# Graph attention layer followed by a graph convolution layer over an adjacency

A Trainium2 kernel in Tile, and a series of changes to it. Each change is traced through the code, then its result is given.

The kernel walks the 3328 padded nodes in 26 blocks of 128 rows. For each block `load` brings in the adjacency rows, and the generator `prep` turns nonzero columns into integer codes with the Vector engine, picks codes by repeated `max` and `match_replace`, and builds offsets for 64 regular slots and up to 40 extras per row. `gather` then fetches table rows by indirect DMA into the four `pg` buffers and into `ge`, while the own row of each node is taken by a direct load. TensorE, VectorE and ScalarE turn them into attention scores and weighted sums in PSUM, and `close` finishes each half block of 64 rows. Tracked dependencies between tiles and slots order the engines, the generators interleave the blocks in code order, and `flag` records any row whose nonzeros were not all found.

## The inputs

The reference program's inputs, by name, type and shape:

~~~text
x: float32 [3327, 128]
adj: float32 [3327, 3327]
L0_gnn_w1: float32 [4, 128, 128]
L0_gnn_w2: float32 [4, 128, 128]
L0_gnn_a: float32 [4, 128]
L0_gnn_Wlin: float32 [4, 128, 128]
L0_gnn_w: float32 [512, 128]
L1_gnn_W: float32 [128, 128]
L1_gnn_b: float32 [128]
~~~

## The kernel

This version passes the check below. Parts that the changes do not touch are left out, as marked.

~~~python
from contextlib import ExitStack
import concourse.bass as bass
import concourse.tile as tile
from concourse import mybir
from concourse.bass import ds
from concourse.masks import make_identity
from concourse._compat import with_exitstack
F32 = mybir.dt.float32
AF = mybir.ActivationFunctionType
OP = mybir.AluOpType
AX = mybir.AxisListType
PSUM = bass.MemoryType.PSUM
P = 128
SLOPE = 0.01
CAP = 8.0
EPS = 1e-5
BANK = 512
def _inv_sqrt(nc, pool, out, v):
    shape = list(v.shape)
    root = pool.tile(shape, F32, name="is_root")
    nc.scalar.activation(root, v, AF.Sqrt)
    r = pool.tile(shape, F32, name="is_r")
    nc.vector.reciprocal(r, root)
    q = pool.tile(shape, F32, name="is_q")
    nc.vector.tensor_mul(q, r, r)
    nc.vector.tensor_mul(q, q, v)
    nc.vector.tensor_scalar(q, q, -0.5, 1.5, op0=OP.mult, op1=OP.add)
    nc.vector.tensor_mul(out, r, q)
def _norm_relu(nc, pool, out, x):
    _, nb, d = x.shape
    big = [P, nb, d]
    tot = pool.tile([P, nb], F32, name="ln_tot")
    nc.vector.tensor_reduce(tot, x, AX.X, OP.add)
    mean = pool.tile([P, nb], F32, name="ln_mean")
    nc.vector.tensor_scalar(mean, tot, 1.0 / d, None, op0=OP.mult)
    nc.vector.tensor_sub(out, x, mean[:, :, None].to_broadcast(big))
    sq = pool.tile(big, F32, name="ln_sq")
    nc.scalar.activation(sq, out, AF.Square)
    sqs = pool.tile([P, nb], F32, name="ln_sqs")
    nc.vector.tensor_reduce(sqs, sq, AX.X, OP.add)
    var = pool.tile([P, nb], F32, name="ln_var")
    nc.vector.tensor_scalar(var, sqs, 1.0 / d, EPS, op0=OP.mult, op1=OP.add)
    rstd = pool.tile([P, nb], F32, name="ln_rstd")
    _inv_sqrt(nc, pool, rstd, var)
    nc.vector.scalar_tensor_tensor(out, out, 0.0, rstd[:, :, None].to_broadcast(big), op0=OP.max, op1=OP.mult)
from collections import deque
from functools import partial
SLOTS = 32
EXTRA = 40
HALF = 64
OVT = 3
FOUND = 2
ROW = 720
COLS = 709
WIDE = 712
FEAT = 64
PROJ = 197
WORK = 133
def _dense_layer0(tc, nc, x, adj, w1, w2, a, wlin, w, x_sb, ident):
    NP, D = x.shape
    H = w1.shape[0]
    NB = NP // P
    BIG = [P, NB, D]
    parts, at = [], 0
    while at < NP:
        width = 2 * BANK if NP - at > 3 * BANK else NP - at
        parts.append((at, width))
        at += width
    x_v = x.rearrange("(b p) d -> p b d", p=P)
# ... lines 70 to 72 left out
    with ExitStack() as l0:
        res = l0.enter_context(tc.tile_pool(name="d_res", bufs=1))
        h_sb = res.tile(BIG, F32, name="d_h")
        hT = res.tile([P, NP], F32, name="d_hT")
        x2T = res.tile([P, H, NP], F32, name="d_x2T")
        w1_sb = res.tile([P, H, D], F32, name="d_w1")
        wlinT = res.tile([P, H, D], F32, name="d_wlinT")
        w_sb = res.tile([P, H, D], F32, name="d_w")
        aT = res.tile([P, H], F32, name="d_aT")
        lin = res.tile([P, H, P], F32, name="d_lin")
        sel = res.tile([P, H, 63], F32, name="d_sel")
        nc.scalar.dma_start(w1_sb, w1.rearrange("h k d -> k h d"))
        nc.scalar.dma_start(w_sb, w.rearrange("(h k) d -> k h d", k=P))
        with tc.tile_pool(name="d_pre", bufs=1) as pre, tc.tile_pool(
            name="d_pre_ps", bufs=4, space=PSUM
        ) as pre_ps:
            w2_sb = pre.tile([P, H, D], F32, name="d_w2")
            nc.scalar.dma_start(w2_sb, w2.rearrange("h k d -> k h d"))
            wlin_sb = pre.tile([P, H, D], F32, name="d_wlin")
            nc.scalar.dma_start(wlin_sb, wlin.rearrange("h o d -> o h d"))
            a_sb = pre.tile([H, D], F32, name="d_a")
            nc.scalar.dma_start(a_sb, a)
            pt = pre_ps.tile([P, H, P], F32, name="d_pre_t")
# ... lines 96 to 98 left out
            pt = pre_ps.tile([P, H, P], F32, name="d_pre_t")
# ... lines 100 to 105 left out
            for b0 in range(0, NB, 4):
                n = min(4, NB - b0)
                pt = pre_ps.tile([P, 4, P], F32, name="d_pre_t")
# ... lines 109 to 111 left out
                for h in range(H):
                    px = pre_ps.tile([P, BANK], F32, name="d_pre_x")
                    nc.tensor.matmul(px[:, :n * P], w2_sb[:, h, :], hT[:, b0 * P:(b0 + n) * P], start=True, stop=True)
                    nc.scalar.copy(x2T[:, h, b0 * P:(b0 + n) * P], px[:, :n * P])
        blk = l0.enter_context(tc.tile_pool(name="d_blk", bufs=1))
        rpool = l0.enter_context(tc.tile_pool(name="d_rpool", bufs=4))
        spool = l0.enter_context(tc.tile_pool(name="d_spool", bufs=2))
        tpool = l0.enter_context(tc.tile_pool(name="d_tpool", bufs=2))
        ps_sc = l0.enter_context(tc.tile_pool(name="d_ps_sc", bufs=2, space=PSUM))
        ps_tr = l0.enter_context(tc.tile_pool(name="d_ps_tr", bufs=1, space=PSUM))
        ps_acc = l0.enter_context(tc.tile_pool(name="d_ps_acc", bufs=1, space=PSUM))
        x_flat = x_sb.rearrange("p b d -> p (b d)")
        with tc.For_i(0, NB, 1) as ib:
            adjb = blk.tile([P, NP], F32, name="d_adjb")
            nc.sync.dma_start(adjb, adj[ds(ib * P, P), :])
            hTb = blk.tile([P, P], F32, name="d_hTb")
            nc.vector.tensor_copy(hTb, hT[:, ds(ib * P, P)])
            pu = ps_tr.tile([P, H, P], F32, name="d_tr")
            for h in range(H):
                nc.tensor.matmul(pu[:, h, :], w1_sb[:, h, :], hTb, start=True, stop=True)
            x1T = blk.tile([P, H, P], F32, name="d_x1T")
            nc.vector.tensor_copy(x1T, pu)
            pp = ps_acc.tile([P, P], F32, name="d_acc")
            for h in range(H):
                nc.tensor.matmul(pp[:, h:h + 1], x1T[:, h, :], aT[:, h:h + 1], start=True, stop=True)
            bias = blk.tile([P, H], F32, name="d_bias")
            nc.vector.tensor_scalar(bias, pp[:, :H], SLOPE / CAP, None, op0=OP.mult)
            outT = blk.tile([P, H, P], F32, name="d_outT")
            for h in range(H):
                s = spool.tile([P, NP], F32, name="d_s")
                for c0, width in parts:
                    chunks = [(o, min(BANK, width - o)) for o in range(0, width, BANK)]
                    ps = ps_sc.tile([P, 3, BANK], F32, name="d_ps")
                    for c, (o, n) in enumerate(chunks):
                        nc.tensor.matmul(ps[:, c, :n], lin[:, h, :], x2T[:, h, c0 + o:c0 + o + n], start=True, stop=False)
                    for m in range(32):
                        rs = []
                        for g in range(4):
                            r = rpool.tile([P, 3 * BANK - 256], F32, name="d_r")
# ... lines 151 to 170 left out
                tot = tpool.tile([P, 1], F32, name="d_tot")
                nc.vector.scalar_tensor_tensor(s, s, 1.0, adjb, op0=OP.mult, op1=OP.mult, accum_out=tot)
                inv = tpool.tile([P, 1], F32, name="d_inv")
                nc.vector.reciprocal(inv, tot)
                pa = ps_acc.tile([P, P], F32, name="d_acc")
                for j0 in range(0, NB, 4):
                    n = min(4, NB - j0)
                    pt = ps_tr.tile([P, 4, P], F32, name="d_tr")
                    for k in range(n):
                        nc.tensor.transpose(pt[:, k, :], s[:, (j0 + k) * P:(j0 + k + 1) * P], ident)
                    sT = tpool.tile([P, 4, P], F32, name="d_sT")
# ... lines 182 to 184 left out
                aggT = tpool.tile([P, P], F32, name="d_aggT")
                nc.vector.tensor_copy(aggT, pa)
                po = ps_tr.tile([P, 4, P], F32, name="d_tr")
                nc.tensor.matmul(po[:, 0, :], aggT, wlinT[:, h, :], start=True, stop=True)
                o1 = tpool.tile([P, P], F32, name="d_o1")
                nc.vector.tensor_scalar(o1, po[:, 0, :], inv, None, op0=OP.mult)
                o2 = tpool.tile([P, P], F32, name="d_o2")
                nc.vector.scalar_tensor_tensor(o2, o1, SLOPE, o1, op0=OP.mult, op1=OP.max)
                pq = ps_tr.tile([P, 4, P], F32, name="d_tr")
                nc.tensor.transpose(pq[:, 0, :], o2, ident)
                nc.vector.tensor_copy(outT[:, h, :], pq[:, 0, :])
            py = ps_acc.tile([P, P], F32, name="d_acc")
# ... lines 197 to 199 left out
def _sparse_layers(tc, nc, x, adj, w1, w2, a, wlin, w, gw, gb, gb_sb, gwT, x_sb, dinv, flag, ident, out):
    NP, D = x.shape
    H = w1.shape[0]
    NB = NP // P
    BIG = [P, NB, D]
    SEG = NP // 64
    NT = 32
    NG = 9
    WT = 8
    NW = NT // WT
    LATE = 1
    with ExitStack() as l0:
        res = l0.enter_context(tc.tile_pool(name="res", bufs=1))
        dram = l0.enter_context(tc.tile_pool(name="dram", bufs=1, space=bass.MemoryType.DRAM))
        tables = [dram.tile([NP + 1, ROW], F32, name=f"table{k}") for k in range(2)]
        hT_d = dram.tile([P, NP], F32, name="hT_d")
        xn_d = dram.tile([NP, D], F32, name="xn_d")
        part1_d = dram.tile([D, NP], F32, name="part1_d")
        part2_d = dram.tile([D, NP], F32, name="part2_d")
        NS = -(-NB // 4)
        AT_d = dram.tile([NS * NP, 4 * P], F32, name="AT_d")
        w1_sb = res.tile([P, H, D], F32, name="w1_sb")
        wlinT = res.tile([P, H, D], F32, name="wlinT")
        w_sb = res.tile([P, H, D], F32, name="w_sb")
        sel = res.tile([P, H, 63], F32, name="sel")
        p_all = res.tile([P, NB, 2 * H], F32, name="p_all")
        code = res.tile([P, NP], mybir.dt.uint16, name="code")
        epos = res.tile([P, 2 * OVT], F32, name="epos")
        tmask = res.tile([P, 16], F32, name="tmask")
        modsel = res.tile([P, P], F32, name="modsel")
        qmask = res.tile([P, 8], F32, name="qmask")
        hoff = res.tile([P, 2], F32, name="hoff")
        lower = res.tile([P, P], F32, name="lower")
        first = res.tile([P, 16], F32, name="first")
        rowid = res.tile([P, 1], F32, name="rowid")
        own = res.tile([P, 2, P], F32, name="own")
        pa = l0.enter_context(tc.tile_pool(name="pa", bufs=1))
        pb = l0.enter_context(tc.tile_pool(name="pb", bufs=2))
        pat = l0.enter_context(tc.tile_pool(name="pat", bufs=3))
        ph = l0.enter_context(tc.tile_pool(name="ph", bufs=2))
        pr = l0.enter_context(tc.tile_pool(name="pr", bufs=2))
        pv = l0.enter_context(tc.tile_pool(name="pv", bufs=1))
        pe_ = l0.enter_context(tc.tile_pool(name="pe", bufs=1))
        ps_tr = l0.enter_context(tc.tile_pool(name="ps_tr", bufs=2, space=PSUM))
        ps_z = l0.enter_context(tc.tile_pool(name="ps_z", bufs=2, space=PSUM))
        ps_s = l0.enter_context(tc.tile_pool(name="ps_s", bufs=1, space=PSUM))
        ps_a = l0.enter_context(tc.tile_pool(name="ps_a", bufs=1, space=PSUM))
        ones = pv.tile([P, D], F32, name="xn")
        nc.vector.memset(ones, 1.0)
        nc.vector.memset(flag, 0.0)
        nc.gpsimd.iota(code, [[-1, NP]], base=NP, channel_multiplier=0, allow_small_or_imprecise_dtypes=True)
        nc.gpsimd.iota(epos, [[-P, 2 * OVT]], base=2 * NP, channel_multiplier=-1, allow_small_or_imprecise_dtypes=True)
        nc.gpsimd.iota(first, [[0, 2], [16, 4], [0, 2]], base=0, channel_multiplier=0, allow_small_or_imprecise_dtypes=True)
        nc.vector.tensor_scalar(first, first, float(NP * ROW), None, op0=OP.add)
        nc.gpsimd.iota(rowid, [[0, 1]], base=0, channel_multiplier=1, allow_small_or_imprecise_dtypes=True)
        nc.vector.tensor_scalar(hoff[:, :1], rowid, float(HALF), float(OVT * P), op0=OP.is_ge, op1=OP.mult)
        nc.vector.tensor_scalar(hoff[:, 1:], hoff[:, :1], float(FOUND * P), None, op0=OP.add)
        nc.vector.memset(own, 0.0)
        nc.vector.tensor_copy(own[:, :, :HALF], ident.rearrange("p (c e) -> p c e", c=2))
        nc.vector.tensor_scalar(rowid, hoff[:, :1], -HALF / (OVT * P), rowid, op0=OP.mult, op1=OP.add)
        for down in (hoff, rowid):
            nc.vector.tensor_scalar(down, down, -1.0, float(NP), op0=OP.mult, op1=OP.add)
        nc.gpsimd.affine_select(tmask, ones[:, :16], [[-8, 16]], OP.is_ge, 0.0, base=0, channel_multiplier=1)
        nc.gpsimd.affine_select(tmask, tmask, [[8, 16]], OP.is_ge, 0.0, base=7, channel_multiplier=-1)
        nc.gpsimd.affine_select(qmask, ones[:, :8], [[-16, 8]], OP.is_ge, 0.0, base=0, channel_multiplier=1)
        nc.gpsimd.affine_select(qmask, qmask, [[16, 8]], OP.is_ge, 0.0, base=15, channel_multiplier=-1)
        nc.gpsimd.affine_select(lower, ones, [[1, P]], OP.is_gt, 0.0, base=0, channel_multiplier=-1)
        nc.gpsimd.affine_select(lower[:, HALF:], lower[:, HALF:], [[0, HALF]], OP.is_ge, 0.0, base=-HALF, channel_multiplier=1)
        class Blk:
            pass
        def bank():
            return ps_tr.tile([P, 4, P], F32, name="tr").rearrange("p a b -> p (a b)")
        def inv_root(y, v):
            n = v.shape[1]
            yi, vi = y.bitcast(mybir.dt.int32), v.bitcast(mybir.dt.int32)
            nc.vector.tensor_scalar(yi, vi, 1, None, op0=OP.arith_shift_right)
            nc.vector.tensor_scalar(yi, yi, -1.0, float(0x5F3759DF), op0=OP.mult, op1=OP.add)
            yield
            q = pb.tile([P, n], F32, name="q")
            for _ in range(3):
                nc.vector.tensor_mul(q, y, y)
                nc.vector.scalar_tensor_tensor(q, q, -0.5, v, op0=OP.mult, op1=OP.mult)
                nc.vector.scalar_tensor_tensor(y, q, 1.5, y, op0=OP.add, op1=OP.mult)
                yield
        def finished(b):
            return max(0, 4 * (b // 4) - 2)
        def load(b):
            blks[b].adjb = pa.tile([P, NP], F32, name="adjb")
            nc.sync.dma_start(blks[b].adjb, adj[b * P:(b + 1) * P, :])
        def prep(b, k):
            adjb = blks[b].adjb
            csum = pb.tile([P, 6], F32, name="csum")
            sums = [4]
            deg = pb.tile([P, 1], F32, name="deg")
            yield
            def tables_step(j0):
                n = min(4, NB - j0)
                pt = ps_tr.tile([P, 4, P], F32, name="tr")
                for q in range(n):
                    nc.tensor.transpose(pt[:, q, :], adjb[:, (j0 + q) * P:(j0 + q + 1) * P], ident)
                at = pat.tile([P, 4, P], F32, name="at") if b else blks[0].at[j0 // 4 % 4]
                nc.scalar.copy(at[:, :n, :], pt[:, :n, :])
                at0 = (b // 4) * NP
                eng = nc.scalar if b else nc.sync
                eng.dma_start(AT_d[at0 + j0 * P:at0 + (j0 + n) * P, b % 4 * P:b % 4 * P + P].rearrange("(b p) c -> p b c", p=P),
                                  at[:, :n, :])
                js = range(min(n, finished(b) - j0))
                if len(js):
                    known.append(known_step(j0, js, at))
            def known_step(j0, js, at):
# ... lines 310 to 314 left out
                if j0 == 0:
                    k.part1 = pb.tile([P, P], F32, name="part1", bufs=1)
# ... lines 317 to 322 left out
            def known_on():
                known[:] = [f for f in known if next(f, "end") != "end"]
            SOME = 8 + 4 * 32
            cand = pb.tile([P, 2, SOME + 4 * 32], F32, name="cand", bufs=1)
# ... lines 327 to 331 left out
            yield
            codes = None
            part = NP // 4
            for sgm in range(64):
                if sgm % 32 == 0:
                    codes = pa.tile([P, 2, part], mybir.dt.uint16, name="codes")
                    for i in range(2):
                        c0 = (sgm // 16 + i) * part
                        nc.vector.scalar_tensor_tensor(codes[:, i], adjb[:, c0:c0 + part], 0.0, code[:, c0:c0 + part],
                                                       op0=OP.not_equal, op1=OP.mult, accum_out=csum[:, sgm // 16 + i:sgm // 16 + i + 1])
                        lo, hi = max(c0, b * P), min(c0 + part, (b + 1) * P)
                        if lo < hi:
                            diag = pb.tile([P, P], F32, name="diag", bufs=1)[:, :hi - lo]
                            mine = codes[:, i, lo - c0:hi - c0]
                            nc.vector.scalar_tensor_tensor(diag, mine, -1.0, ident[:, lo - b * P:hi - b * P], op0=OP.mult, op1=OP.mult,
                                                           accum_out=csum[:, sums[0]:sums[0] + 1])
                            nc.vector.tensor_tensor(mine, mine, diag, OP.add)
                            sums[0] += 1
                        yield
                c = sgm // 32
                nc.vector.max(cand[:, c, 8:].rearrange("p (r s) -> p r s", s=32)[:, :, sgm % 32],
                              codes.rearrange("p a b -> p (a b)")[:, sgm % 32 * SEG:(sgm % 32 + 1) * SEG])
                if sgm % 32 == 31:
                    nc.vector.max(cand[:, c, :8], cand[:, c, SOME:])
                if sgm % 4 == 3:
                    yield
# ... lines 358 to 368 left out
            if b:
                k.hTb = pb.tile([P, P], F32, name="hTb")
                nc.sync.dma_start(k.hTb, hT_d[:, b * P:(b + 1) * P])
            hTb = k.hTb
            nc.scalar.activation(adjb, adjb, AF.Copy, accum_out=deg)
            if 0 < b < NB - 1:
                load(b + 1)
            lists = pb.tile([P, 64 + 46], F32, name="lists")
            k.lists = lists
            flat = cand[:, :, :SOME]
            def select(r):
                top = lists[:, 8 * r:8 * r + 8]
                nc.vector.max(top, flat)
                yield
                if 8 * r + 8 < 2 * SLOTS + EXTRA:
                    nc.vector.match_replace(out=flat, in_to_replace=top, in_values=flat, imm_value=0.0)
                yield
            for r in range(SLOTS // 4):
                yield from select(r)
            lq = pb.tile([P, 4, 8, 16], F32, name="lq", bufs=1)
            nc.vector.tensor_tensor(lq, modsel.rearrange("p (q s) -> p q s", q=8)[:, None].to_broadcast([P, 4, 8, 16]),
                                    lists[:, :64].rearrange("p (c s) -> p c s", c=4)[:, :, None, :].to_broadcast([P, 4, 8, 16]), OP.mult)
            yield
            yield
            yield
            pm = bank()
            for c in range(4):
                nc.tensor.matmul(pm[:, 16 * c:16 * c + 16], lq[:, c].rearrange("p q s -> p (q s)"), tmask, start=True, stop=True)
            yield
            idx = pb.tile([P, NW, 16], mybir.dt.int32, name="idx")
            nc.vector.scalar_tensor_tensor(idx, pm[:, :64].rearrange("p (c t) -> p c t", c=4), -float(ROW),
                                           first[:, None, :].to_broadcast([P, NW, 16]), op0=OP.mult, op1=OP.add)
            k.idx = idx
            yield
            for r in range(SLOTS // 4, SLOTS // 4 + EXTRA // 8):
                yield from select(r)
            dv = pb.tile([P, 3], F32, name="dv", bufs=4)
            nc.vector.tensor_scalar(dv[:, 1:2], deg, 1.0, 1e-30, op0=OP.add, op1=OP.max)
            nc.vector.tensor_scalar(dv[:, 2:], deg, 1.0, 0.0, op0=OP.add, op1=OP.is_gt)
            k.dv = dv
            yield
            ext = lists[:, 64:]
            some = pb.tile([P, EXTRA], F32, name="some")
            cnt = pb.tile([P, 1], F32, name="cnt")
            nc.vector.tensor_scalar(some, ext[:, :EXTRA], 0.0, None, op0=OP.is_gt, op1=OP.add, accum_out=cnt)
            nc.scalar.copy(ext[:, 41:42], rowid)
            nc.scalar.copy(ext[:, 42:42 + H], p_all[:, b, H:])
            yield
            yield
            pm = bank()
            nc.tensor.matmul(pm[:, :1], lower, cnt, start=True, stop=True)
            yield
            nc.vector.tensor_sub(ext[:, 40:41], hoff[:, :1], pm[:, :1])
            end = pb.tile([P, 1], F32, name="end")
            nc.vector.tensor_sub(end, ext[:, 40:41], cnt)
            yield
            lsum = pb.tile([P, 1], F32, name="lsum")
            nc.vector.tensor_reduce(lsum, lists[:, :64 + EXTRA], AX.X, OP.add)
            miss = pb.tile([P, 1], F32, name="miss")
            nc.vector.tensor_reduce(miss, csum[:, :sums[0]], AX.X, OP.add)
            nc.vector.tensor_tensor(miss, lsum, miss, OP.not_equal)
            nc.vector.tensor_add(flag, flag, miss)
            nc.vector.tensor_tensor(miss, end, hoff[:, 1:], OP.is_lt)
            nc.vector.tensor_add(flag, flag, miss)
            yield
            oi = pb.tile([P, 2 * OVT * P], F32, name="oi")
            places = [t.rearrange("p (c e) -> p c e", c=2)[:, :, :FOUND * P] for t in (oi, code[:, :2 * OVT * P])]
            nc.scalar.copy(oi.rearrange("p (c e) -> p c e", c=2)[:, :, FOUND * P:], own)
            nc.vector.tensor_scalar(places[0], places[1], ext[:, 40:41], None, op0=OP.is_le)
            yield
            nc.vector.scalar_tensor_tensor(places[0], places[1], end, places[0], op0=OP.is_gt, op1=OP.mult)
            k.oi = oi
            yield
            yield
            yield
            pm = bank()
            ex_ps = pm[:, :2 * OVT * 46].rearrange("p (t c) -> p t c", c=46)
            for t in range(2 * OVT):
                nc.tensor.matmul(ex_ps[:, t, :], oi[:, t * P:(t + 1) * P], ext, start=True, stop=True)
            yield
            ex = pb.tile([P, 2 * OVT, 46], F32, name="ex")
            nc.scalar.copy(ex, ex_ps)
            yield
            rel = pb.tile([P, 2 * OVT], F32, name="rel")
            nc.vector.tensor_sub(rel, epos, ex[:, :, 40])
            big = [P, 2 * OVT, EXTRA]
            hit = pb.tile(big, F32, name="lq", bufs=1)
            nc.vector.tensor_tensor(hit, rel[:, :, None].to_broadcast(big), code[:, None, :EXTRA].to_broadcast(big), OP.is_equal)
            yield
            nc.vector.tensor_mul(hit, hit, ex[:, :, :EXTRA])
            hits = pb.tile([P, 2 * OVT], F32, name="hits")
            nc.vector.tensor_reduce(hits, hit, AX.X, OP.add)
            idxo = pb.tile([P, 2, OVT], mybir.dt.int32, name="idxo")
# ... lines 462 to 467 left out
            x1b = pb.tile([P, H * D], F32, name="x1b")
# ... lines 469 to 473 left out
            x1n = pb.tile([P, H, P], F32, name="x1n")
            nc.scalar.activation(x1n, pm[:, :H * P].rearrange("p (h i) -> p h i", h=H), AF.Copy, scale=-1.0)
            pmx = pb.tile([P, 16, H], F32, name="pmx")
# ... lines 477 to 482 left out
            pex = pb.tile([P, 16, H], F32, name="pex")
            nc.scalar.copy(pex, pm[:, :16 * H].rearrange("p (t h) -> p t h", h=H))
            k.x1b, k.x1n, k.pex = x1b, x1n, pex
            yield
        def rows_in():
            state["turn"] += 1
            return pgs[state["turn"] % 4].tile([P, WT, WIDE], F32, name="g")
        def gather(b, hb, w):
            k = blks[b]
            tab = tables[hb].rearrange("r (c u) -> (r c) u", u=1)
            if w == NW:
                if b + hb == 0:
                    state["over"] = pe_.tile([P, OVT, WIDE], F32, name="ge")
                    nc.vector.memset(state["over"][HALF:, FOUND:], 0.0)
                g, n, at = state["over"], FOUND, k.idxo[:, hb]
                rows = b * P + HALF * hb
                nc.sync.dma_start(g[:HALF, FOUND, :COLS], tables[hb][rows:rows + HALF, :COLS])
            else:
                g, n, at = rows_in(), WT, k.idx[:, w, WT * hb:WT * hb + WT]
            def one(t):
                lo = 16 * (t // 2) if w < NW else 0
                return nc.gpsimd.indirect_dma_start(out=g[:, t, lo:COLS], out_offset=None, in_=tab,
                                                    in_offset=bass.IndirectOffsetOnAxis(ap=at[:, t:t + 1], axis=0))
            queue.extend((k, hb, w, partial(one, t)) for t in range(n))
            k.g[hb, w] = g
        def weights(b, hb):
            assert blks[b].turned
            c0 = b % 4 * P + HALF * hb
            nc.sync.dma_start(tables[hb][:NP, :HALF].rearrange("(p r) c -> p r c", p=P),
                              AT_d[b // 4 * NP:(b // 4 + 1) * NP, c0:c0 + HALF].rearrange("(p r) c -> p r c", p=P))
        def stage_z(k, hb, m, slot):
            n = 4 * P if m < 8 else OVT * P
# ... lines 515 to 517 left out
            for hp in range(2):
                z = ps_z.tile([P, 2, BANK], F32, name="z")
                r = pr.tile([P, 2, BANK], F32, name=f"r{hp}")
# ... lines 521 to 539 left out
        def stage_r(k, hb, m, rs):
            n = 4 * P if m < 8 else OVT * P
            at = m % 2
            if at == 0:
                k.s = ps_s.tile([P, BANK], F32, name="s")
            for h in range(H):
                nc.tensor.matmul(k.s[32 * h:32 * h + 32, :n], sel[:, h, 31 - at:63 - at], rs[h // 2][:, h % 2, :n],
                                 start=(at == 0), stop=(at == 1 or m == 8))
        def finish(k, hb, w):
            g, s = k.g.pop((hb, w)), k.s
            nt, nk, nm = (WT, 4, 2) if w < NW else (OVT, OVT, 1)
            ssb = ph.tile([P, BANK], F32, name="ssb", bufs=1)
            nc.scalar.copy(ssb[:, :nk * P], s[:, :nk * P])
            if w < NW:
                wq = pb.tile([P, WT, 8], F32, name="wq")
# ... lines 555 to 558 left out
            pt = ps_tr.tile([P, 4, P], F32, name="tr")
# ... lines 560 to 562 left out
            sc = pb.tile([P, WT, H], F32, name="sc")
# ... lines 564 to 570 left out
            th = pb.tile([P, WT, H], F32, name="th")
            nc.scalar.activation(th[:, :nt], sc[:, :nt], AF.Tanh, scale=1.0 / CAP)
            pe = pb.tile([P, WT, H], F32, name="pe")
# ... lines 574 to 576 left out
            if w == 0:
                k.ag = ps_a.tile([P, 2, 256], F32, name="ag")
            ag = k.ag
            if w < NW:
                wt = pv.tile([P, WT, H, 8], F32, name="wt", bufs=2)
# ... lines 582 to 594 left out
            am = pb.tile([P, OVT, HALF], F32, name="am", bufs=1)
            wo = pv.tile([P, OVT, 8, H, 8], F32, name="wo")
# ... lines 597 to 612 left out
        def close(k, hb):
            ag, b = k.ag, k.b
            yield
            rec = pv.tile([P, 2], F32, name="rec")
# ... lines 617 to 619 left out
            agn = pv.tile([P, 2, D], F32, name="agn")
# ... lines 621 to 625 left out
            pt = ps_tr.tile([P, 4, P], F32, name="tr")
            for u in range(2):
                nc.tensor.transpose(pt[:, u, :], agn[:, u, :], ident)
            if hb == 0:
                k.agT = pv.tile([P, 16, H, 8], F32, name="agT")
# ... lines 631 to 635 left out
            po = ps_tr.tile([P, 4, P], F32, name="tr")
# ... lines 637 to 639 left out
            outT = pv.tile([P, H, P], F32, name="outT")
# ... lines 641 to 646 left out
            py = ps_tr.tile([P, 4, P], F32, name="tr")
# ... lines 648 to 650 left out
            xn = pv.tile([P, D], F32, name="xn")
            st = pb.tile([P, 1], F32, name="st")
# ... lines 653 to 656 left out
            two = pv.tile([P, 2, D], F32, name="agn")
# ... lines 658 to 662 left out
            pt = ps_tr.tile([P, 4, P], F32, name="tr")
# ... lines 664 to 667 left out
            rs = pb.tile([P, 2], F32, name="rs")
            yield from inv_root(rs, k.dv[:, :2])
            nc.vector.tensor_mul(dinv[:, b:b + 1], rs[:, 1:], k.dv[:, 2:])
            ph1 = ps_tr.tile([P, 4, P], F32, name="tr")
# ... lines 672 to 684 left out
        NCODE = 20
        NLIST = 42
        NPREP = 72
        SLOTP = 6 * 2 * NG
        AHEAD = 0.5
# ... lines 690 to 695 left out
        def advance(upto):
            for b in range(NB):
                while done[b] < NPREP and b * NPREP + done[b] < upto:
                    if next(preps[b], "end") == "end":
                        done[b] = NPREP
                    else:
                        done[b] += 1
                        assert done[b] < NPREP
# ... lines 704 to 717 left out
        def allow(kind):
            state[kind] += 1
        def issue():
            queue.popleft()[-1]()
        def trickle():
            while queue:
                issue()
        def arrived(k, hb, w):
            while any(q[0] is k and q[1:3] == (hb, w) for q in queue):
                issue()
        def slot():
            state["slot"] += 1
            t = state["slot"] / SLOTP
            for todo in (tails, ends):
                todo[:] = [f for f in todo if next(f, "end") != "end"]
            advance(NPREP * (1 + t + min(1.0, t) * AHEAD))
            fetch()
            trickle()
            if state["early"] is not None and next(state["early"], "end") == "end":
                state["early"] = None
        PIECE = 11
        PAIR = 2
        BEGUN = 12
        strips = {}
        early = {s: range(finished(4 * s), finished(4 * s) + BEGUN) for s in (1, 2, 3) if finished(4 * s) + BEGUN < NB - 3}
        def columns(v, part):
            at = 0
            while at < len(part):
                s, j = part[at]
                n = 1
                while n < 4 and at + n < len(part) and part[at + n] == (s, j + n):
                    n += 1
                w = min(4, NB - 4 * s) * P
                yield v[:, at:at + n, :w], AT_d[s * NP + j * P:s * NP + (j + n) * P, :w].rearrange("(j p) i -> p j i", p=P)
                at += n
        def strip(part):
            g = rows_in()
            v = g.rearrange("p t c -> p (t c)")[:, :PIECE * 4 * P].rearrange("p (j i) -> p j i", j=PIECE)
            for k, (to, of) in enumerate(columns(v, part)):
                eng = nc.scalar if k % 2 else nc.sync
                eng.dma_start(to, of)
            for at, key in enumerate(part):
                strips[key] = v[:, at]
        def begin():
# ... lines 762 to 765 left out
            thirds = pa.tile([P, NP], F32, name="adjb")[:, :3 * PAIR * BANK].rearrange("p (k j i) -> p k j i", k=3, j=PAIR)
            def bring(k):
                if k < len(pairs):
                    for to, of in columns(thirds[:, k % 3], pairs[k]):
                        nc.sync.dma_start(to, of)
# ... lines 771 to 775 left out
            for i, (s, j) in enumerate(work):
# ... lines 777 to 782 left out
                if j == early[s][-1]:
                    part2 = pv.tile([P, H, P], F32, name="outT").rearrange("p h i -> p (h i)")
# ... lines 785 to 788 left out
        def first_column(s):
            return early[s][-1] + 1 if s in early else finished(4 * s)
        def strip_in(s):
            n = min(4, NB - 4 * s)
            r0 = pr.tile([P, 2, BANK], F32, name="r0").rearrange("p k (b d) -> p k b d", b=4)[:, :, :n]
            r1 = pr.tile([P, 2, BANK], F32, name="r1").rearrange("p k (b d) -> p k b d", b=4)[:, :, :n]
            rows = slice(4 * s * P, (4 * s + n) * P)
            nc.sync.dma_start(r0[:, 0], xn_d[rows, :].rearrange("(b p) d -> p b d", p=P))
            if finished(4 * s):
                nc.sync.dma_start(r1[:, 0], part1_d[:, rows].rearrange("p (b i) -> p b i", b=n))
            if s in early:
                nc.sync.dma_start(r0[:, 1], part2_d[:, rows].rearrange("p (b i) -> p b i", b=n))
            return n, rows, r0, r1
        def strip_out(s, po, n, rows, r0, r1):
# ... lines 803 to 812 left out
            pt = ps_tr.tile([P, 4, P], F32, name="tr")
# ... lines 814 to 824 left out
        def layer1():
            ending, sums, ins = [], {}, {}
            for i, (s, j) in enumerate(work):
# ... lines 828 to 830 left out
                if s not in sums:
                    sums[s] = ps_z.tile([P, 2, BANK], F32, name="z")[:, 0]
# ... lines 833 to 847 left out
        with tc.tile_pool(name="pre", bufs=1) as pre, ExitStack() as images:
            lent = pe_.tile([P, OVT, WIDE], F32, name="ge").rearrange("p t c -> p (t c)")[:, :16 * P]
            blks[0].at = list(lent.rearrange("p (i k c) -> p i k c", i=4, k=4)[:, i] for i in range(4))
            lent = [pr.tile([P, 2, BANK], F32, name=name) for name in ("r0", "r1", "r0", "r1")]
# ... lines 852 to 855 left out
            cens = {lo: pre.tile([P, hi - lo, D], F32, name=f"cen{lo}") for lo, hi in spans if lo != 4}
            cens[4] = lent[0].rearrange("p k (b d) -> p (k b) d", d=D)
            turned = [lent[1][:, i] for i in range(2)]
            room = [images.enter_context(tc.tile_pool(name=f"image{i}", bufs=1)).tile(
# ... lines 860 to 866 left out
            rq3 = pre.tile([P, 8, 16], F32, name="rq3")
            nc.gpsimd.affine_select(rq3, ones[:, :1].to_broadcast([P, 8, 16]), [[-1, 8], [-8, 16]], OP.is_equal, 0.0,
                                    base=0, channel_multiplier=1)
            rq = pre.tile([P, 8], F32, name="rq")
            nc.vector.tensor_reduce(rq, rq3, AX.X, OP.add)
            nc.vector.tensor_copy(modsel.rearrange("p (q s) -> p q s", q=8), rq[:, :, None].to_broadcast([P, 8, 16]))
            mean = pre.tile([P, NB, 2], F32, name="mean")
            wa = pre.tile([P, 3 * H], F32, name="wa")
            zero = pre.tile([1, ROW // 3], F32, name="zero")
# ... lines 876 to 878 left out
            def norm(b0, n):
                st6 = pre.tile([P, n, 6], F32, name=f"st{b0}")
# ... lines 881 to 883 left out
                var = pre.tile([P, n], F32, name=f"var{b0}")
                nc.vector.tensor_scalar(var, mean[:, b0:b0 + n, 1], EPS, None, op0=OP.add)
                neg = pre.tile([P, n], F32, name=f"neg{b0}")
                nc.vector.tensor_scalar(neg, mean[:, b0:b0 + n, 0], -1.0, None, op0=OP.mult)
                rstd = pre.tile([P, n], F32, name=f"rstd{b0}")
# ... lines 889 to 897 left out
            def weights_of_scores():
                nc.vector.tensor_mul(prod, w2_sb, a_bc)
                nc.vector.tensor_reduce(wa[:, :H], prod, AX.X, OP.add)
                nc.vector.tensor_mul(prod, w1_sb, a_bc)
                nc.vector.tensor_reduce(wa[:, H:2 * H], prod, AX.X, OP.add)
                nc.vector.tensor_scalar(wa[:, 2 * H:], wa[:, H:2 * H], SLOPE, None, op0=OP.mult)
                nc.vector.tensor_scalar(wa[:, :H], wa[:, :H], SLOPE, None, op0=OP.mult)
            K = -(-NB // 4)
            imgs, hTs = {}, {}
            def features(i):
                b0, n = 4 * i, min(4, NB - 4 * i)
                img = room[i]
                nc.gpsimd.memset(img[:, :n, P + H:PROJ - FEAT], 1.0)
                nc.gpsimd.memset(img[:, :, COLS - FEAT:], 0.0)
                cen, rstd = normed.pop(b0)
                nc.vector.tensor_mul(img[:, :n, :P], cen, rstd[:, :, None].to_broadcast([P, n, D]))
                imgs[i] = img
            def turn(i):
                b0, n = 4 * i, min(4, NB - 4 * i)
                pt = ps_s.tile([P, BANK], F32, name="s")
                for k in range(n):
                    nc.tensor.transpose(pt[:, k * P:(k + 1) * P], imgs[i][:, k, :P], ident)
                hTs[i] = turned[i % 2]
                nc.scalar.copy(hTs[i][:, :n * P], pt[:, :n * P])
                nc.scalar.dma_start(hT_d[:, b0 * P:(b0 + n) * P], hTs[i][:, :n * P])
            def store(i, t):
                b0, n = 4 * i, min(4, NB - 4 * i)
                nc.sync.dma_start(tables[t][b0 * P:(b0 + n) * P, FEAT:].rearrange("(b p) c -> p b c", p=P), imgs[i][:, :n, :])
            def products(i):
# ... lines 927 to 929 left out
                for k0 in range(0, n, 2):
                    pz = ps_z.tile([P, 2, BANK], F32, name="z")
# ... lines 932 to 935 left out
                px = ps_a.tile([P, 2, 256], F32, name="ag")[:, 0, :12 * H].rearrange("p (k c) -> p k c", k=4)
# ... lines 937 to 945 left out
            a_sb = pre.tile([H, D], F32, name="a_sb")
            nc.sync.dma_start(a_sb, a)
            gw_sb = pre.tile([P, D], F32, name="gw_sb")
# ... lines 949 to 951 left out
            def turn_parameters():
                aT = pre.tile([P, H], F32, name="aT")
                pt = ps_z.tile([P, 2, BANK], F32, name="z")[:, 0].rearrange("p (h i) -> p h i", h=H)
# ... lines 955 to 957 left out
                pt = ps_z.tile([P, 2, BANK], F32, name="z")[:, 0].rearrange("p (h i) -> p h i", h=H)
# ... lines 959 to 964 left out
            with tc.manual_schedule():
                normed = {}
                def norms():
                    lo, hi = spans.pop(0)
                    cen, rstd = norm(lo, hi - lo)
                    for b0 in range(lo, hi, 4):
                        part = slice(b0 - lo, min(b0 + 4, hi) - lo)
                        normed[b0] = cen[:, part], rstd[:, part]
                def ahead(n):
                    while len(made) < min(n, K):
                        made.append(features(len(made)))
# ... lines 976 to 981 left out
                blks[0].hTb = pb.tile([P, P], F32, name="hTb")
# ... lines 983 to 1007 left out
        pgs = [l0.enter_context(tc.tile_pool(name=f"pg{i}", bufs=1)) for i in range(4)]
# ... lines 1009 to 1037 left out
def _dense_layer1(tc, nc, adj, gb_sb, gwT, x_sb, dinv, ident, out):
    NP = adj.shape[0]
    NB = NP // P
    D = gwT.shape[1]
    BIG = [P, NB, D]
    with ExitStack() as l1:
        res = l1.enter_context(tc.tile_pool(name="res1", bufs=1))
        apool = l1.enter_context(tc.tile_pool(name="apool", bufs=3))
        tpool = l1.enter_context(tc.tile_pool(name="tpool1", bufs=4))
        ps_t = l1.enter_context(tc.tile_pool(name="ps_t", bufs=4, space=PSUM))
        ps_o = l1.enter_context(tc.tile_pool(name="ps_o", bufs=2, space=PSUM))
        h1 = res.tile(BIG, F32, name="h1")
        _norm_relu(nc, res, h1, x_sb)
        hw = res.tile(BIG, F32, name="hw")
        for b0 in range(0, NB, 4):
            n = min(4, NB - b0)
            pt = ps_t.tile([P, 4, P], F32, name="pt")
            for k in range(n):
                nc.tensor.transpose(pt[:, k, :], h1[:, b0 + k, :], ident)
            h1T = tpool.tile([P, 4, P], F32, name="tT")
            nc.scalar.copy(h1T[:, :n, :], pt[:, :n, :])
            for k in range(n):
                po = ps_o.tile([P, D], F32, name="po")
# ... lines 1061 to 1063 left out
        for ib in range(NB):
            adjb = apool.tile([P, NP], F32, name="adj1")
            nc.sync.dma_start(adjb, adj[ib * P:(ib + 1) * P, :])
            po = ps_o.tile([P, D], F32, name="po")
            for j0 in range(0, NB, 4):
                n = min(4, NB - j0)
                pt = ps_t.tile([P, 4, P], F32, name="pt")
                for k in range(n):
                    nc.tensor.transpose(pt[:, k, :], adjb[:, (j0 + k) * P:(j0 + k + 1) * P], ident)
                aT1 = tpool.tile([P, 4, P], F32, name="tT")
# ... lines 1074 to 1079 left out
            t = tpool.tile([P, D], F32, name="t")
            nc.vector.tensor_add(t, po, hw[:, ib, :])
            t2 = tpool.tile([P, D], F32, name="t2")
            nc.scalar.activation(t2, t, AF.Relu, scale=dinv[:, ib:ib + 1])
            y = tpool.tile([P, D], F32, name="y")
# ... lines 1085 to 1100 left out
):
    nc = tc.nc
    NP, D = x.shape
    NB = NP // P
    BIG = [P, NB, D]
    const = ctx.enter_context(tc.tile_pool(name="const", bufs=1))
    ident = const.tile([P, P], F32, name="ident")
    make_identity(nc, ident)
    x_sb = const.tile(BIG, F32, name="x_sb")
    dinv = const.tile([P, NB], F32, name="dinv")
    flag = const.tile([P, 1], F32, name="flag")
    gwT = const.tile([P, D], F32, name="gwT")
    gb_sb = const.tile([P, D], F32, name="gb_sb")
    _sparse_layers(tc, nc, x, adj, w1, w2, a, wlin, w, gw, gb, gb_sb, gwT, x_sb, dinv, flag, ident, out)
    with tc.tile_pool(name="chk", bufs=1) as chk, tc.tile_pool(name="chk_ps", bufs=1, space=PSUM) as chk_ps:
        one = chk.tile([P, 1], F32, name="one")
        nc.vector.memset(one, 1.0)
        pf = chk_ps.tile([1, 1], F32, name="chk_f")
        nc.tensor.matmul(pf, flag, one, start=True, stop=True)
        missed = chk.tile([1, 1], mybir.dt.int32, name="missed")
# ... lines 1121 to 1125 left out
_N, _D = 3327, 128
_NPAD = 3328
def kernel(x, adj, L0_gnn_w1, L0_gnn_w2, L0_gnn_a, L0_gnn_Wlin, L0_gnn_w, L1_gnn_W, L1_gnn_b):
# ... lines 1129 to 1144 left out
    for name, v in given.items():
        v = _np.ascontiguousarray(v)
        arrays[f"in_{name}_dram"] = v
        args.append(nc.dram_tensor(f"in_{name}_dram", v.shape, mybir.dt.from_np(v.dtype), kind="ExternalInput").ap())
    args.append(nc.dram_tensor("out_0_dram", (_NPAD, _D), F32, kind="ExternalOutput").ap())
# ... lines 1150 to 1154 left out
~~~

## The check

Each version is built for the chip and then run in the instruction-level simulator with its race detector on. The run must end, and the outputs must be finite and agree with the reference within bounds. A version can fail by a data race (a PSUM bank conflict among them), a semaphore race, a deadlock, NaN or inf, wrong values, a read of memory that it has not written, or a refusal by the build. The simulator fills memory that was never written with NaN and refuses most reads of bytes that still belong to an earlier tile. Tile gives a tile its slot at its first write; tiles of one tag take their slots in the order in which the code first writes them, while other ready work may be reordered; a deadlock over slots is found when the kernel is built.

## Change 1, to the kernel above

~~~diff
--- before.py
+++ after.py
@@ -232,7 +232,6 @@
         lower = res.tile([P, P], F32, name="lower")
         first = res.tile([P, 16], F32, name="first")
         rowid = res.tile([P, 1], F32, name="rowid")
-        own = res.tile([P, 2, P], F32, name="own")
         pa = l0.enter_context(tc.tile_pool(name="pa", bufs=1))
         pb = l0.enter_context(tc.tile_pool(name="pb", bufs=2))
         pat = l0.enter_context(tc.tile_pool(name="pat", bufs=3))
@@ -254,8 +253,6 @@
         nc.gpsimd.iota(rowid, [[0, 1]], base=0, channel_multiplier=1, allow_small_or_imprecise_dtypes=True)
         nc.vector.tensor_scalar(hoff[:, :1], rowid, float(HALF), float(OVT * P), op0=OP.is_ge, op1=OP.mult)
         nc.vector.tensor_scalar(hoff[:, 1:], hoff[:, :1], float(FOUND * P), None, op0=OP.add)
-        nc.vector.memset(own, 0.0)
-        nc.vector.tensor_copy(own[:, :, :HALF], ident.rearrange("p (c e) -> p c e", c=2))
         nc.vector.tensor_scalar(rowid, hoff[:, :1], -HALF / (OVT * P), rowid, op0=OP.mult, op1=OP.add)
         for down in (hoff, rowid):
             nc.vector.tensor_scalar(down, down, -1.0, float(NP), op0=OP.mult, op1=OP.add)
@@ -341,7 +338,7 @@
                                                        op0=OP.not_equal, op1=OP.mult, accum_out=csum[:, sgm // 16 + i:sgm // 16 + i + 1])
                         lo, hi = max(c0, b * P), min(c0 + part, (b + 1) * P)
                         if lo < hi:
-                            diag = pb.tile([P, P], F32, name="diag", bufs=1)[:, :hi - lo]
+                            diag = pb.tile([P, P], F32, name="lq", bufs=1)[:, :hi - lo]
                             mine = codes[:, i, lo - c0:hi - c0]
                             nc.vector.scalar_tensor_tensor(diag, mine, -1.0, ident[:, lo - b * P:hi - b * P], op0=OP.mult, op1=OP.mult,
                                                            accum_out=csum[:, sums[0]:sums[0] + 1])
@@ -433,7 +430,9 @@
             yield
             oi = pb.tile([P, 2 * OVT * P], F32, name="oi")
             places = [t.rearrange("p (c e) -> p c e", c=2)[:, :, :FOUND * P] for t in (oi, code[:, :2 * OVT * P])]
-            nc.scalar.copy(oi.rearrange("p (c e) -> p c e", c=2)[:, :, FOUND * P:], own)
+            own = oi.rearrange("p (c u e) -> p c u e", c=2, e=HALF)[:, :, 2 * FOUND:]
+            for u in range(2):
+                nc.scalar.activation(own[:, :, u], ident.rearrange("p (c e) -> p c e", c=2), AF.Copy, scale=1.0 - u)
             nc.vector.tensor_scalar(places[0], places[1], ext[:, 40:41], None, op0=OP.is_le)
             yield
             nc.vector.scalar_tensor_tensor(places[0], places[1], end, places[0], op0=OP.is_gt, op1=OP.mult)
~~~

The change drops the resident tile `own`, writes the own-row places of `oi` by two scaled copies of `ident`, and gives `diag` the tag `lq`. Two things are to be checked: whether the single `lq` slot is free, in code order, at each first write of `diag`, `lq` and `hit`, and whether the two activations write every own-row column of `oi` with the values `own` held.

In one `prep`, tag `lq` is first written as `diag`, then `lq`, then `hit`. `part` is 832, so blocks 6 and 19 straddle a boundary and use `diag` twice; the others use it once. `diag` is last read by the `tensor_tensor` that follows it, `lq` by four matmuls into `pm`, `hit` by the `tensor_reduce` into `hits`; each read stands before the next first write. `advance` reaches block b + 1 only with `upto` above (b + 1) * 72, when its loop has already driven block b to the end. The slot of 4 * 8 * 16 = 512 floats holds the 128 of `diag` and the 240 of `hit`.

`oi` has 768 columns, viewed as 2 by 6 by 64. `2 * FOUND` leaves pieces 4 and 5, columns 256 to 383 of each half. Pass 0 copies the halves of `ident` with scale 1.0 into piece 4; pass 1 scales finite zeros and ones by 0.0 into piece 5. These are the values `own` held, and `places` writes columns 0 to 255, so the matmuls read only written columns.

Verdict: it passes the check.

Result: the version passed the check.

## Change 2, on top of change 1

~~~diff
--- before.py
+++ after.py
@@ -49,7 +49,6 @@
 EXTRA = 40
 HALF = 64
 OVT = 3
-FOUND = 2
 ROW = 720
 COLS = 709
 WIDE = 712
@@ -252,7 +251,7 @@
         nc.vector.tensor_scalar(first, first, float(NP * ROW), None, op0=OP.add)
         nc.gpsimd.iota(rowid, [[0, 1]], base=0, channel_multiplier=1, allow_small_or_imprecise_dtypes=True)
         nc.vector.tensor_scalar(hoff[:, :1], rowid, float(HALF), float(OVT * P), op0=OP.is_ge, op1=OP.mult)
-        nc.vector.tensor_scalar(hoff[:, 1:], hoff[:, :1], float(FOUND * P), None, op0=OP.add)
+        nc.vector.tensor_scalar(hoff[:, 1:], hoff[:, :1], float(OVT * P), None, op0=OP.add)
         nc.vector.tensor_scalar(rowid, hoff[:, :1], -HALF / (OVT * P), rowid, op0=OP.mult, op1=OP.add)
         for down in (hoff, rowid):
             nc.vector.tensor_scalar(down, down, -1.0, float(NP), op0=OP.mult, op1=OP.add)
@@ -285,8 +284,7 @@
             nc.sync.dma_start(blks[b].adjb, adj[b * P:(b + 1) * P, :])
         def prep(b, k):
             adjb = blks[b].adjb
-            csum = pb.tile([P, 6], F32, name="csum")
-            sums = [4]
+            csum = pb.tile([P, 4], F32, name="csum")
             deg = pb.tile([P, 1], F32, name="deg")
             yield
             def tables_step(j0):
@@ -336,14 +334,6 @@
                         c0 = (sgm // 16 + i) * part
                         nc.vector.scalar_tensor_tensor(codes[:, i], adjb[:, c0:c0 + part], 0.0, code[:, c0:c0 + part],
                                                        op0=OP.not_equal, op1=OP.mult, accum_out=csum[:, sgm // 16 + i:sgm // 16 + i + 1])
-                        lo, hi = max(c0, b * P), min(c0 + part, (b + 1) * P)
-                        if lo < hi:
-                            diag = pb.tile([P, P], F32, name="lq", bufs=1)[:, :hi - lo]
-                            mine = codes[:, i, lo - c0:hi - c0]
-                            nc.vector.scalar_tensor_tensor(diag, mine, -1.0, ident[:, lo - b * P:hi - b * P], op0=OP.mult, op1=OP.mult,
-                                                           accum_out=csum[:, sums[0]:sums[0] + 1])
-                            nc.vector.tensor_tensor(mine, mine, diag, OP.add)
-                            sums[0] += 1
                         yield
                 c = sgm // 32
                 nc.vector.max(cand[:, c, 8:].rearrange("p (r s) -> p r s", s=32)[:, :, sgm % 32],
@@ -372,16 +362,13 @@
                 load(b + 1)
             lists = pb.tile([P, 64 + 46], F32, name="lists")
             k.lists = lists
-            flat = cand[:, :, :SOME]
-            def select(r):
-                top = lists[:, 8 * r:8 * r + 8]
-                nc.vector.max(top, flat)
-                yield
-                if 8 * r + 8 < 2 * SLOTS + EXTRA:
-                    nc.vector.match_replace(out=flat, in_to_replace=top, in_values=flat, imm_value=0.0)
-                yield
-            for r in range(SLOTS // 4):
-                yield from select(r)
+            for c in range(2):
+                for r in range(SLOTS // 8):
+                    top = lists[:, SLOTS * c + 8 * r:SLOTS * c + 8 * r + 8]
+                    nc.vector.max(top, cand[:, c, :SOME])
+                    yield
+                    nc.vector.match_replace(out=cand[:, c, :SOME], in_to_replace=top, in_values=cand[:, c, :SOME], imm_value=0.0)
+                    yield
             lq = pb.tile([P, 4, 8, 16], F32, name="lq", bufs=1)
             nc.vector.tensor_tensor(lq, modsel.rearrange("p (q s) -> p q s", q=8)[:, None].to_broadcast([P, 4, 8, 16]),
                                     lists[:, :64].rearrange("p (c s) -> p c s", c=4)[:, :, None, :].to_broadcast([P, 4, 8, 16]), OP.mult)
@@ -397,8 +384,14 @@
                                            first[:, None, :].to_broadcast([P, NW, 16]), op0=OP.mult, op1=OP.add)
             k.idx = idx
             yield
-            for r in range(SLOTS // 4, SLOTS // 4 + EXTRA // 8):
-                yield from select(r)
+            flat = cand[:, :, :SOME]
+            for r in range(EXTRA // 8):
+                top = lists[:, 64 + 8 * r:64 + 8 * r + 8]
+                nc.vector.max(top, flat)
+                yield
+                if r < EXTRA // 8 - 1:
+                    nc.vector.match_replace(out=flat, in_to_replace=top, in_values=flat, imm_value=0.0)
+                yield
             dv = pb.tile([P, 3], F32, name="dv", bufs=4)
             nc.vector.tensor_scalar(dv[:, 1:2], deg, 1.0, 1e-30, op0=OP.add, op1=OP.max)
             nc.vector.tensor_scalar(dv[:, 2:], deg, 1.0, 0.0, op0=OP.add, op1=OP.is_gt)
@@ -422,20 +415,16 @@
             lsum = pb.tile([P, 1], F32, name="lsum")
             nc.vector.tensor_reduce(lsum, lists[:, :64 + EXTRA], AX.X, OP.add)
             miss = pb.tile([P, 1], F32, name="miss")
-            nc.vector.tensor_reduce(miss, csum[:, :sums[0]], AX.X, OP.add)
+            nc.vector.tensor_reduce(miss, csum, AX.X, OP.add)
             nc.vector.tensor_tensor(miss, lsum, miss, OP.not_equal)
             nc.vector.tensor_add(flag, flag, miss)
             nc.vector.tensor_tensor(miss, end, hoff[:, 1:], OP.is_lt)
             nc.vector.tensor_add(flag, flag, miss)
             yield
             oi = pb.tile([P, 2 * OVT * P], F32, name="oi")
-            places = [t.rearrange("p (c e) -> p c e", c=2)[:, :, :FOUND * P] for t in (oi, code[:, :2 * OVT * P])]
-            own = oi.rearrange("p (c u e) -> p c u e", c=2, e=HALF)[:, :, 2 * FOUND:]
-            for u in range(2):
-                nc.scalar.activation(own[:, :, u], ident.rearrange("p (c e) -> p c e", c=2), AF.Copy, scale=1.0 - u)
-            nc.vector.tensor_scalar(places[0], places[1], ext[:, 40:41], None, op0=OP.is_le)
-            yield
-            nc.vector.scalar_tensor_tensor(places[0], places[1], end, places[0], op0=OP.is_gt, op1=OP.mult)
+            nc.vector.tensor_scalar(oi, code[:, :2 * OVT * P], ext[:, 40:41], None, op0=OP.is_le)
+            yield
+            nc.vector.scalar_tensor_tensor(oi, code[:, :2 * OVT * P], end, oi, op0=OP.is_gt, op1=OP.mult)
             k.oi = oi
             yield
             yield
@@ -490,12 +479,7 @@
             k = blks[b]
             tab = tables[hb].rearrange("r (c u) -> (r c) u", u=1)
             if w == NW:
-                if b + hb == 0:
-                    state["over"] = pe_.tile([P, OVT, WIDE], F32, name="ge")
-                    nc.vector.memset(state["over"][HALF:, FOUND:], 0.0)
-                g, n, at = state["over"], FOUND, k.idxo[:, hb]
-                rows = b * P + HALF * hb
-                nc.sync.dma_start(g[:HALF, FOUND, :COLS], tables[hb][rows:rows + HALF, :COLS])
+                g, n, at = pe_.tile([P, OVT, WIDE], F32, name="ge"), OVT, k.idxo[:, hb]
             else:
                 g, n, at = rows_in(), WT, k.idx[:, w, WT * hb:WT * hb + WT]
             def one(t):
~~~

The change removes `FOUND`, the `diag` subtraction and the direct own-row load, selects `SLOTS` entries from each half of `cand` before the extras, and gathers all `OVT` parts of a per-call `ge` tile. Two things are to be checked: whether `lists` and the `OVT * P` places hold every nonzero, diagonal included, and whether the single `ge` slot is released before the next `gather` first writes it.

The four columns of `csum` are written at `sgm` 0 and 32, two each, from codes that keep the diagonal. `lists` takes four rounds of 8 from each `cand[:, c, :SOME]`, then five from `flat`: 104 columns, each round but the last clearing what it took, and 26 yields as the 13 rounds of `select` had. All codes together sum to at most 3328 * 3329 / 2, about 5.5 million, below the 2^24 up to which the Trainium skill's page "VectorE: DVE Perf Modes" calls integers exact, so a lost entry raises `flag`. `hoff[:, 1:]` now lies 384 places on, the `OVT * P` that `oi` compares. The diagonal is gathered like any entry.

The version it starts from puts every half into one tile, `state["over"]`; its correctness requires each half's last read to precede the next half's writes in code. The calls of `gather` are unchanged, and the first write of a new `ge` is now an indirect DMA, no earlier than the removed load, so the slot's release waits only on earlier code. `lo` is 0 there, so each of three gathers fills 128 partitions up to `COLS`, replacing the memset.

Verdict: it passes the check.

Result: the version passed the check.

## Change 3, to the kernel above

~~~diff
--- before.py
+++ after.py
@@ -425,7 +425,7 @@
             lsum = pb.tile([P, 1], F32, name="lsum")
             nc.vector.tensor_reduce(lsum, lists[:, :64 + EXTRA], AX.X, OP.add)
             miss = pb.tile([P, 1], F32, name="miss")
-            nc.vector.tensor_reduce(miss, csum[:, :sums[0]], AX.X, OP.add)
+            nc.vector.tensor_reduce(miss, csum, AX.X, OP.add)
             nc.vector.tensor_tensor(miss, lsum, miss, OP.not_equal)
             nc.vector.tensor_add(flag, flag, miss)
             nc.vector.tensor_tensor(miss, end, hoff[:, 1:], OP.is_lt)
~~~

The change widens the input of the `tensor_reduce` that produces `miss` from `csum[:, :sums[0]]` to the whole `csum` tile. Two things are to be checked: whether each of the six `csum` columns has been written for every block `b`, however its diagonal falls across the four parts, and whether the comparison of `miss` with `lsum` adds to `flag` only for rows with missing entries.

`csum` is a fresh tile `[P, 6]` in each `prep`. The scan over `codes` writes `csum[:, sgm // 16 + i:sgm // 16 + i + 1]` for `sgm` 0 and 32 and `i` 0 and 1, which is columns 0, 1, 2 and 3. Columns from 4 on are written only under `if lo < hi`, once for each part that the block's diagonal meets. Parts are 3328 / 4 = 832 columns wide and blocks 128. Boundary 832 cuts block 6, boundary 2496 cuts block 19, and 1664 falls exactly between blocks 12 and 13. Blocks 6 and 19 write columns 4 and 5; the other 24, block 0 among them, write column 4 alone.

In block 0 `sums[0]` therefore ends at 5, while `nc.vector.tensor_reduce(miss, csum, AX.X, OP.add)` also reads column 5 of `csum`. No memset or other printed write covers it, so there is no producer to wait for and the read meets unwritten bytes.

The comparison comes after that read. A chip would add whatever the slot held, which can make `miss` differ from `lsum` and raise `flag` for rows that lack nothing.

Verdict: it reads memory that it has not written, or goes out of bounds.

Result: the version read memory that it had not written, or went out of bounds.

~~~text
RuntimeError: Attempt to read data for sbuf tensor csum_248 (id: 55) accessed memory that's partially uninitialized
~~~
